# A change to a kernel

A Trainium2 kernel in Tile for eight cores. Each change is traced through the code before it is run; then its result is given, and at the end why.

## The inputs

From the reference program:

~~~python
kernel_name = 'mk_seq_postln_d1_jaxref_r8_73e5c8'
~~~

The reference program's inputs, by name, type and shape, before any split over the cores:

~~~text
L0_attn_x: bfloat16 [2, 1024, 256]
L0_attn_w_dkv: bfloat16 [256, 64]
L0_attn_w_kr: bfloat16 [256, 64]
L0_attn_w_uk: bfloat16 [64, 2048]
L0_attn_w_uv: bfloat16 [64, 2048]
L0_attn_w_dq: bfloat16 [256, 192]
L0_attn_w_qr: bfloat16 [192, 1024]
L0_attn_w_uq: bfloat16 [192, 2048]
L0_attn_w_o: bfloat16 [2048, 256]
L0_ffn_w1: bfloat16 [682, 256]
L0_ffn_w3: bfloat16 [682, 256]
L0_ffn_w2: bfloat16 [256, 682]
~~~

## The kernel

This version passes the check below. Lines that stand in the diff are not repeated here, as marked.

~~~python
# ... lines 1 to 4 stand in the diff
BF = mybir.dt.bfloat16
HF = mybir.dt.float16
F32 = mybir.dt.float32
ACT = mybir.ActivationFunctionType
ALU = mybir.AluOpType
# ... lines 10 to 71 stand in the diff
            for b in range(2):
# ... lines 73 to 153 stand in the diff
            sl = slice(j * 128, (j + 1) * 128)
            nc.tensor.matmul(ab[:, 0, 0:256], wqr[:, sl], cq[:, 0, :], start=True, stop=False)
# ... lines 156 to 276 stand in the diff
            nc.vector.bn_stats(st[:], src)
            nc.vector.bn_aggr(mv[:], st[:])
            ve = wp.tile([128, 1], F32, name="ve")
            nc.vector.tensor_scalar(out=ve[:], in0=mv[:, 1:2], scalar1=EPS, scalar2=None, op0=ALU.add)
# ... lines 281 to 325 stand in the diff
~~~

## The check

Each version is built for the chip and then run in the instruction-level simulator with its race detector on. The run must end, and the outputs must be finite and agree with the reference within bounds. A version can fail by a data race, a semaphore race, a deadlock, NaN or inf, wrong values, a read of memory that it has not written, or a refusal by the build. The simulator fills memory that was never written with NaN and refuses most reads of bytes that still belong to an earlier tile. Tile gives a tile its slot at its first write; tiles of one tag take their slots in the order in which the code first writes them, while other ready work may be reordered; a deadlock over slots is found when the kernel is built. The race detector takes semaphore waits and drains, with what follows from them, as order. Queue order serves between TensorE's matmuls and transposes, except in the row-tile case below; on another engine it does not order a compute instruction's write after an earlier compute instruction's read, whatever the distance. It also counts as data races, when nothing orders them, two engines on one PSUM bank and 32-partition quadrant, reads included; two matmuls from different row tiles of one tiling mode into one bank and quadrant; and two Pool instructions in which different Q7 cores both read or both write the same 16 partitions, the cores being counted from each operand's start partition. A wait on an engine's compute instruction covers its earlier compute instructions. Most reads of SBUF or PSUM bytes last written under another tensor's name are refused, padding included.

## Change 1, to the kernel above

~~~diff
--- before.py
+++ after.py
@@ -1,4 +1,6 @@
 import numpy as np
+import ml_dtypes
+from contextlib import ExitStack
 import concourse.bass as bass
 import concourse.tile as tile
 from concourse import mybir
@@ -10,62 +12,128 @@
 AX = mybir.AxisListType
 S = 1024
 D = 256
-H = 16
 TOK = 256
 HID = 682
-SHIFT = 58.0
+HS = 86
+SHIFT = 60.0
 SCALE = float(1.0 / np.sqrt(np.float32(192.0)))
 EPS = 1e-5
+ALL8 = ("core_a", "core_b", "hbm")
 def input_shard_spec():
-    return {"L0_attn_x": ("core_a", None, None)}
+    return {
+        "L0_attn_x": ("core_a", None, None),
+        "L0_attn_w_uq": (None, ALL8),
+        "L0_attn_w_uk": (None, ALL8),
+        "L0_attn_w_uv": (None, ALL8),
+        "L0_attn_w_o": (ALL8, None),
+        "L0_ffn_w2": (ALL8, None),
+    }
 def _tables():
     inv = 1.0 / 10000.0 ** (np.arange(0, 64, 2, dtype=np.float32) / 64.0)
     ang = np.arange(S, dtype=np.float32)[:, None] * inv[None, :].astype(np.float32)
-    c, s = np.cos(ang).T, np.sin(ang).T
-    cc = np.repeat(c, 2, axis=0)
-    ss = np.repeat(s, 2, axis=0)
+    cc = np.repeat(np.cos(ang).T, 2, axis=0)
+    ss = np.repeat(np.sin(ang).T, 2, axis=0)
     ss[0::2] *= -1.0
-    t = np.stack([np.concatenate([cc, cc]), np.concatenate([ss, ss])], axis=1)
-    return np.ascontiguousarray(t).astype(np.float32)
+    full = np.stack([np.concatenate([cc, cc]), np.concatenate([ss, ss])], axis=1)
+    keys = np.concatenate([full[0:64, :, 0:512], full[64:128, :, 512:1024]], axis=0)
+    return np.ascontiguousarray(full).astype(np.float16), np.ascontiguousarray(keys).astype(np.float16)
 def kernel(tc: tile.TileContext, ins: dict, outs: list) -> None:
     nc = tc.nc
     x = ins["L0_attn_x"]
     g = lambda n: ins["L0_attn_" + n]
     f = lambda n: ins["L0_ffn_" + n]
     out = outs[0]
-    pid = nc.sync.partition_id()
-    off = (pid % 4) * TOK
-    table = nc.inline_tensor(_tables().astype(np.float16), name="rope_tab")
-    eye = nc.inline_tensor(np.eye(128, dtype=np.float16), name="eye_tab")
-    from contextlib import ExitStack
+    groups = [list(range(8))]
+    full_np, keys_np = _tables()
+    table = nc.inline_tensor(full_np, name="rope_tab")
+    ktable = nc.inline_tensor(keys_np, name="rope_keys")
+    eye_h = nc.inline_tensor(np.eye(128, dtype=np.float16), name="eye_h")
+    eye_b = nc.inline_tensor(np.eye(128, dtype=ml_dtypes.bfloat16), name="eye_b")
+    mk = np.ones((8, 128), np.float32)
+    mk[7, 0:6] = 0.0
+    mask_t = nc.inline_tensor(mk, name="mask_t")
     with ExitStack() as es:
         cp = es.enter_context(tc.sbuf_pool(name="const", bufs=1))
         wp = es.enter_context(tc.sbuf_pool(name="work", bufs=2))
-        ppool = es.enter_context(tc.sbuf_pool(name="pt", bufs=3))
+        ppool = es.enter_context(tc.sbuf_pool(name="pt", bufs=4))
         psS = es.enter_context(tc.psum_pool(name="psS", bufs=2))
         psA = es.enter_context(tc.psum_pool(name="psA", bufs=1))
         psB = es.enter_context(tc.psum_pool(name="psB", bufs=1))
-        def ld(shape, src, name, dt=BF, eng=None):
-            t = cp.tile(shape, dt, name=name)
-            (eng or nc.sync).dma_start(out=t[:], in_=src)
-            return t
-        xb = ld([128, 8, 256], x[0].rearrange("(t p) d -> p t d", p=128), "xb")
-        wk = cp.tile([128, 2, 128], BF, name="wk")
-        nc.scalar.dma_start(out=wk[:, :, 0:64], in_=g("w_kr").rearrange("(c p) n -> p c n", p=128))
-        nc.scalar.dma_start(out=wk[:, :, 64:128], in_=g("w_dkv").rearrange("(c p) n -> p c n", p=128))
+        xb = [cp.tile([128, 4, 256], BF, name=f"xb{i}") for i in range(2)]
+        eyeb = cp.tile([128, 128], BF, name="eyeb")
+        eyeh = cp.tile([128, 128], HF, name="eyeh")
+        wuqs = cp.tile([128, 2, 256], BF, name="wuqs")
+        wuks = cp.tile([64, 256], BF, name="wuks")
+        wk = cp.tile([128, 2, 192], BF, name="wk")
         wdq = cp.tile([128, 2, 256], BF, name="wdq")
-        nc.scalar.dma_start(out=wdq[:, :, 0:192], in_=g("w_dq").rearrange("(c p) n -> p c n", p=128))
-        nc.scalar.dma_start(out=wdq[:, :, 192:256], in_=g("w_dq")[:, 128:192].rearrange("(c p) n -> p c n", p=128))
-        eyeh = ld([128, 128], eye[:, :], "eyeh", HF, nc.scalar)
-        tab = ld([128, 2, S], table[:, :, :], "tab", HF, nc.scalar)
-        xo = ld([128, 2, 256], x[0, bass.ds(off, TOK), :].rearrange("(t p) d -> p t d", p=128), "xo")
-        tabo = ld([128, 2, TOK], table[:, :, bass.ds(off, TOK)], "tabo", HF)
-        wqr = ld([128, 1024], g("w_qr")[0:128, :], "wqr")
+        kt = cp.tile([128, 2, 512], HF, name="kt")
+        qt = cp.tile([128, 2, TOK], HF, name="qt")
+        wqr = cp.tile([128, 1024], BF, name="wqr")
         wqr2 = cp.tile([128, 1024], BF, name="wqr2")
         wqr2r = cp.tile([128, 1024], BF, name="wqr2r")
+        wqrs = cp.tile([128, 1024], BF, name="wqrs")
+        wuvs = cp.tile([64, 256], BF, name="wuvs")
+        wos = cp.tile([128, 2, 256], BF, name="wos")
+        w13 = cp.tile([HS, 2, 256], BF, name="w13")
+        w2s = cp.tile([32, 688], BF, name="w2s")
+        xo = cp.tile([128, 2, 256], BF, name="xo")
+        mask = cp.tile([128, 1], F32, name="mask")
+        nc.sync.dma_start(out=xb[0][:], in_=x[0, 0:512].rearrange("(t p) d -> p t d", p=128))
+        nc.sync.dma_start(out=xb[1][:], in_=x[0, 512:1024].rearrange("(t p) d -> p t d", p=128))
+        nc.scalar.dma_start(out=eyeb[:], in_=eye_b[:, :])
+        nc.scalar.dma_start(out=wuqs[:, 0, :], in_=g("w_uq")[0:128, :])
+        nc.scalar.dma_start(out=wuqs[0:64, 1, :], in_=g("w_uq")[128:192, :])
+        nc.scalar.dma_start(out=wuqs[64:128, 1, :], in_=g("w_uq")[128:192, :])
+        nc.scalar.dma_start(out=wuks[:], in_=g("w_uk")[:, :])
+        nc.sync.dma_start(out=wk[:, :, 0:64], in_=g("w_kr").rearrange("(c p) n -> p c n", p=128))
+        nc.sync.dma_start(out=wk[:, :, 64:128], in_=g("w_dkv").rearrange("(c p) n -> p c n", p=128))
+        nc.scalar.dma_start(out=wdq[:, :, 0:192], in_=g("w_dq").rearrange("(c p) n -> p c n", p=128))
+        nc.sync.dma_start(out=wqr[:], in_=g("w_qr")[0:128, :])
+        nc.sync.dma_start(out=kt[:], in_=ktable[:, :, :])
         nc.sync.dma_start(out=wqr2[0:64, :], in_=g("w_qr")[128:192, :])
         nc.sync.dma_start(out=wqr2r[64:128, :], in_=g("w_qr")[128:192, :])
-        wqrs = cp.tile([128, 1024], BF, name="wqrs")
+        pid = nc.sync.partition_id()
+        off = (pid % 4) * TOK
+        nc.sync.dma_start(out=qt[:], in_=table[:, :, bass.ds(off, TOK)])
+        nc.sync.dma_start(out=eyeh[:], in_=eye_h[:, :])
+        nc.sync.dma_start(out=wuvs[:], in_=g("w_uv")[:, :])
+        nc.sync.dma_start(out=wos[:], in_=g("w_o").rearrange("(h p) n -> p h n", p=128))
+        hoff = nc.s_assert_within(pid * HS - (pid // 7) * 6, 0, HID - HS,
+                                  skip_runtime_bounds_check_because="pid <= 7, and pid // 7 takes the last slice back to HID - HS")
+        nc.gpsimd.memset(w2s[:, 602:608], 0.0)
+        for i, n in enumerate(("w1", "w3")):
+            nc.sync.dma_start(out=w13[:, i, :], in_=f(n)[bass.ds(hoff, HS), :])
+        nc.sync.dma_start(out=w2s[:, 0:602], in_=f("w2")[:, 0:602])
+        nc.sync.dma_start(out=w2s[:, 608:688], in_=f("w2")[:, 602:682])
+        nc.sync.dma_start(out=mask[:], in_=mask_t[bass.ds(pid, 1), :].rearrange("a p -> p a"))
+        nc.sync.dma_start(out=xo[:], in_=x[0, bass.ds(off, TOK), :].rearrange("(t p) d -> p t d", p=128))
+        mhalf = cp.tile([128, 1], F32, name="mhalf")
+        nc.gpsimd.memset(mhalf[:], -0.5)
+        ones = cp.tile([128, 128], F32, name="ones")
+        nc.gpsimd.memset(ones[:], 1.0)
+        nshift = cp.tile([128, 1], F32, name="nshift")
+        nc.gpsimd.memset(nshift[:], -SHIFT)
+        pid_pe = nc.tensor.partition_id()
+        off_pe = (pid_pe % 4) * TOK
+        wqk_all = cp.tile([128, 8, 256], HF, name="wqk_all")
+        wvo_all = cp.tile([128, 8, 256], HF, name="wvo_all")
+        wqk_own = cp.tile([128, 256], HF, name="wqk_own")
+        tT = cp.tile([128, 640], BF, name="tT")
+        p = psA.tile([128, 640], BF, name="ps_a")
+        for h in range(2):
+            for r in range(2):
+                nc.tensor.transpose(p[:, (h * 2 + r) * 128:(h * 2 + r + 1) * 128], wuqs[:, r, h * 128:(h + 1) * 128], eyeb[:])
+            nc.tensor.transpose(p[:, 512 + h * 64:576 + h * 64], wuks[:, h * 128:(h + 1) * 128], eyeb[0:64, 0:64])
+        nc.vector.tensor_copy(tT[:], p[:])
+        p = psB.tile([128, 2, 128], F32, name="ps_l")
+        for r in range(2):
+            for h in range(2):
+                nc.tensor.matmul(p[:, r, (1 - h) * 64:(2 - h) * 64], tT[:, (h * 2 + r) * 128:(h * 2 + r + 1) * 128],
+                                 tT[:, 512 + h * 64:576 + h * 64], start=True, stop=True)
+        nc.vector.tensor_copy(wqk_own[:], p[:].rearrange("p r n -> p (r n)"))
+        with tc.collective(replica_groups=groups, shared_outs=[wqk_all[:]], sems=1) as cc:
+            inc = cc.remote_dma_broadcast_einops(wqk_all[:], wqk_own[:], remote_sem=cc.sems[0], repeat="R p f -> S p R f")
+            cc.wait_inc(cc.sems[0], inc, acquire=[wqk_all[:]])
         def swap(dst, src, eng):
             d = dst.rearrange("p (i two) -> p i two", two=2)
             v = src.rearrange("p (i two) -> p i two", two=2)
@@ -73,81 +141,56 @@
                 eng.tensor_copy(d[:, :, b], v[:, :, 1 - b])
         wks = cp.tile([128, 2, 64], BF, name="wks")
         for c in range(2):
-            swap(wks[:, c, :], wk[:, c, 0:64], nc.vector)
-        for hf in range(4):
-            sl = slice(hf * 256, hf * 256 + 256)
+            swap(wks[:, c, :], wk[:, c, 0:64], nc.gpsimd)
+        nc.gpsimd.tensor_copy(wk[:, :, 128:192], wk[:, :, 64:128])
+        nc.gpsimd.tensor_copy(wdq[:, :, 192:256], wdq[:, :, 128:192])
+        for hf in range(2):
+            sl = slice(hf * 512, hf * 512 + 512)
             swap(wqrs[:, sl], wqr[:, sl], nc.gpsimd)
             swap(wqr2[64:128, sl], wqr2r[64:128, sl], nc.gpsimd)
-        wuq = ld([128, 2048], g("w_uq")[0:128, :], "wuq")
-        wuq2 = cp.tile([128, 8, 128], BF, name="wuq2")
-        rem = g("w_uq")[128:192, :].rearrange("r (j two c) -> two r j c", two=2, c=128)
-        nc.sync.dma_start(out=wuq2[0:64], in_=rem[0])
-        nc.sync.dma_start(out=wuq2[64:128], in_=rem[1])
-        wuk = ld([64, 2048], g("w_uk")[:, :], "wuk")
-        wuv = ld([64, 2048], g("w_uv")[:, :], "wuv")
-        wo = ld([128, 16, 256], g("w_o").rearrange("(h p) n -> p h n", p=128), "wo")
-        wn = []
-        for n in ("w1", "w3"):
-            t = cp.tile([128, 6, 256], BF, name=n + "n")
-            nc.gpsimd.memset(t[:, 5, :], 0.0)
-            nc.sync.dma_start(out=t[:, 0:5, :], in_=f(n)[0:640, :].rearrange("(c p) n -> p c n", p=128))
-            nc.sync.dma_start(out=t[0:42, 5, :], in_=f(n)[640:682, :])
-            wn.append(t)
-        w2n = ld([128, 2, HID], f("w2").rearrange("(c p) n -> p c n", p=128), "w2n")
-        wn.append(w2n)
-        eyeb = cp.tile([128, 128], BF, name="eyeb")
-        nc.vector.tensor_copy(eyeb[:], eyeh[:])
-        nshift = cp.tile([128, 1], F32, name="nshift")
-        nc.vector.memset(nshift[:], -SHIFT)
-        mhalf = cp.tile([128, 2], F32, name="mhalf")
-        nc.gpsimd.memset(mhalf[:], -0.5)
         xT = cp.tile([128, 2, S], BF, name="xT")
-        xoT = cp.tile([128, 2, TOK], BF, name="xoT")
-        for c in range(2):
-            p = psS.tile([128, 1024], BF, name="ps_s")
-            for t in range(8):
-                nc.tensor.transpose(p[:, t * 128:(t + 1) * 128], xb[:, t, c * 128:(c + 1) * 128], eyeb[:])
-            (nc.vector.tensor_copy if c == 0 else nc.scalar.copy)(xT[:, c, :], p[:])
-        p = psA.tile([128, 2, 256], BF, name="ps_a")
-        for c in range(2):
-            for t in range(2):
-                nc.tensor.transpose(p[:, c, t * 128:(t + 1) * 128], xo[:, t, c * 128:(c + 1) * 128], eyeb[:])
-        nc.vector.tensor_copy(xoT[:], p[:])
-        kn = cp.tile([128, S], HF, name="kn")
-        kf = cp.tile([128, S], HF, name="kf")
         for n in range(2):
-            sl = slice(n * 512, (n + 1) * 512)
-            pk = psS.tile([128, 2, 512], F32, name="ps_s")
-            for c in range(2):
-                nc.tensor.matmul(pk[:, 0, :], wk[:, c, :], xT[:, c, sl], start=c == 0, stop=c == 1)
-            for c in range(2):
-                nc.tensor.matmul(pk[0:64, 1, :], wks[:, c, :], xT[:, c, sl], start=c == 0, stop=c == 1)
-            ta = wp.tile([64, 2, 512], HF, name="kta")
-            nc.vector.tensor_tensor(out=ta[:], in0=pk[0:64], in1=tab[0:64, :, sl], op=ALU.mult)
-            nc.vector.tensor_tensor(out=kn[0:64, sl], in0=ta[:, 0], in1=ta[:, 1], op=ALU.add)
-            nc.scalar.copy(kn[64:128, sl], pk[64:128, 0, :])
-            nc.vector.tensor_copy(kf[0:64, sl], kn[64:128, sl])
-            nc.vector.tensor_copy(kf[64:128, sl], kn[0:64, sl])
-        v1 = cp.tile([128, 8, 65], HF, name="v1")
-        nc.gpsimd.memset(v1[:, :, 64:65], 1.0)
-        pv = psB.tile([128, 8, 64], F32, name="ps_l")
-        for t in range(8):
-            for c in range(2):
-                nc.tensor.matmul(pv[:, t, :], xT[:, c, t * 128:(t + 1) * 128], wk[:, c, 64:128], start=c == 0, stop=c == 1)
-        nc.scalar.copy(v1[:, :, 0:64], pv[:])
+            p = psS.tile([128, 2, 512], BF, name="ps_s")
+            for c in range(2):
+                for t in range(4):
+                    nc.tensor.transpose(p[:, c, t * 128:(t + 1) * 128], xb[n][:, t, c * 128:(c + 1) * 128], eyeb[:])
+            nc.vector.tensor_copy(xT[:, 0, n * 512:(n + 1) * 512], p[:, 0, :])
+            nc.scalar.copy(xT[:, 1, n * 512:(n + 1) * 512], p[:, 1, :])
         cq = cp.tile([128, 2, TOK], HF, name="cq")
         pc = psA.tile([128, 2, 256], F32, name="ps_a")
         for m in range(2):
             for c in range(2):
-                nc.tensor.matmul(pc[:, m, :], wdq[:, c, m * 128:(m + 1) * 128], xoT[:, c, :], start=c == 0, stop=c == 1)
+                nc.tensor.matmul(pc[:, m, :], wdq[:, c, m * 128:(m + 1) * 128], xT[:, c, bass.ds(off_pe, TOK)], start=c == 0, stop=c == 1)
         nc.vector.tensor_copy(cq[:], pc[:])
-        wukT = cp.tile([128, 16, 64], BF, name="wukT")
-        p = psS.tile([128, 16, 64], BF, name="ps_s")
-        for h in range(16):
-            nc.tensor.transpose(p[:, h, :], wuk[:, h * 128:(h + 1) * 128], eyeb[0:64, 0:64])
-        nc.scalar.copy(wukT[:], p[:])
+        kn = cp.tile([128, S], HF, name="kn")
+        kf = cp.tile([128, S], HF, name="kf")
+        pk = psS.tile([128, 2, 512], F32, name="ps_s")
+        for i, wsrc in enumerate((wk, wks)):
+            for c in range(2):
+                for n in range(2):
+                    nc.tensor.matmul(pk[n * 64:n * 64 + 64, i, :], wsrc[:, c, 0:64], xT[:, c, n * 512:(n + 1) * 512], start=c == 0, stop=c == 1)
+        pl = psS.tile([128, 2, 512], F32, name="ps_s")
+        for n in range(2):
+            for c in range(2):
+                nc.tensor.matmul(pl[:, n, :], wk[:, c, 64:192], xT[:, c, n * 512:(n + 1) * 512], start=c == 0, stop=c == 1)
+        ta = wp.tile([128, 2, 512], HF, name="kta")
+        nc.vector.tensor_tensor(out=ta[:], in0=pk[:], in1=kt[:], op=ALU.mult)
+        nc.scalar.copy(kn[64:128, :], pl[64:128].rearrange("p n k -> p (n k)"))
+        nc.vector.tensor_tensor(out=kn[0:64, 0:512], in0=ta[0:64, 0], in1=ta[0:64, 1], op=ALU.add)
+        nc.vector.tensor_tensor(out=kf[64:128, 512:1024], in0=ta[64:128, 0], in1=ta[64:128, 1], op=ALU.add)
+        nc.vector.tensor_copy(kn[0:64, 512:1024], kf[64:128, 512:1024])
+        nc.vector.tensor_copy(kf[64:128, 0:512], kn[0:64, 0:512])
+        nc.scalar.copy(kf[0:64, :], pl[0:64].rearrange("p n k -> p (n k)"))
+        v1 = cp.tile([128, 8, 65], HF, name="v1")
+        nc.gpsimd.memset(v1[:, :, 64:65], 1.0)
+        def values():
+            pv = psB.tile([128, 8, 64], F32, name="ps_l")
+            for t in range(8):
+                for c in range(2):
+                    nc.tensor.matmul(pv[:, t, :], xT[:, c, t * 128:(t + 1) * 128], wk[:, c, 64:128], start=c == 0, stop=c == 1)
+            nc.vector.tensor_copy(v1[:, :, 0:64], pv[:])
         olat = cp.tile([128, 2, 16, 64], HF, name="olat")
-        lsum = cp.tile([128, 16, 2], F32, name="lsum")
+        lsum = cp.tile([128, 2, 16], F32, name="lsum")
         qs = {}
         def qprep(j):
             ab = psA.tile([128, 2, 512], F32, name="ps_a")
@@ -156,121 +199,101 @@
             nc.tensor.matmul(ab[:, 1, 0:256], wqrs[:, sl], cq[:, 0, :], start=True, stop=False)
             nc.tensor.matmul(ab[:, 0, 0:256], wqr2[0:64, sl], cq[0:64, 1, :], start=False, stop=True)
             nc.tensor.matmul(ab[:, 1, 0:256], wqr2[64:128, sl], cq[64:128, 1, :], start=False, stop=True)
-            for i in range(2):
-                hh = 2 * j + i
-                nc.tensor.matmul(ab[:, i, 256:512], wuq[:, hh * 128:(hh + 1) * 128], cq[:, 0, :], start=True, stop=False)
-            for i in range(2):
-                r = slice(i * 64, i * 64 + 64)
-                nc.tensor.matmul(ab[:, i, 256:512], wuq2[r, j, :], cq[r, 1, :], start=False, stop=True)
-            qn = wp.tile([128, 2, 256], HF, name="qn")
-            nc.vector.tensor_copy(qn[:], ab[:, :, 256:512])
-            ta = wp.tile([128, 2, 256], HF, name="qta")
-            nc.vector.tensor_tensor(out=ta[:], in0=ab[:, :, 0:256], in1=tabo[:], op=ALU.mult)
-            pl = psB.tile([128, 256], F32, name="ps_l")
-            nc.tensor.matmul(pl[64:128, :], wukT[:, 2 * j, :], qn[:, 0, :], start=True, stop=True)
-            nc.tensor.matmul(pl[0:64, :], wukT[:, 2 * j + 1, :], qn[:, 1, :], start=True, stop=True)
-            q = wp.tile([128, 2, 256], HF, name="q", bufs=3)
-            nc.gpsimd.tensor_tensor(out=q[0:64, 0, :], in0=ta[0:64, 0, :], in1=ta[0:64, 1, :], op=ALU.add)
-            nc.gpsimd.tensor_tensor(out=q[64:128, 1, :], in0=ta[64:128, 0, :], in1=ta[64:128, 1, :], op=ALU.add)
-            nc.vector.tensor_copy(q[64:128, 0, :], pl[64:128, :])
-            nc.vector.tensor_copy(q[0:64, 1, :], pl[0:64, :])
+            pq = psB.tile([128, 256], F32, name="ps_l")
+            nc.tensor.matmul(pq[:], wqk_all[:, j, 0:128], cq[:, 0, :], start=True, stop=False)
+            nc.tensor.matmul(pq[:], wqk_all[0:64, j, 128:256], cq[0:64, 1, :], start=False, stop=True)
+            tq = wp.tile([128, 2, 256], HF, name="qta")
+            nc.vector.tensor_tensor(out=tq[:], in0=ab[:, :, 0:256], in1=qt[:], op=ALU.mult)
+            q = cp.tile([128, 2, 256], HF, name=f"q{j}")
+            nc.gpsimd.tensor_tensor(out=q[0:64, 0, :], in0=tq[0:64, 0, :], in1=tq[0:64, 1, :], op=ALU.add)
+            nc.gpsimd.tensor_tensor(out=q[64:128, 1, :], in0=tq[64:128, 0, :], in1=tq[64:128, 1, :], op=ALU.add)
+            nc.vector.tensor_copy(q[64:128, 0, :], pq[64:128, :])
+            nc.vector.tensor_copy(q[0:64, 1, :], pq[0:64, :])
             qs[j] = q
         pts = {}
-        def scores(h):
+        def scores(h, b):
             q = qs[h // 2]
             k = kn if h % 2 == 0 else kf
-            pt = ppool.tile([128, 8, 256], BF, name="ptile")
-            for half in range(2):
-                ps = psS.tile([128, 4, 256], F32, name="ps_s")
-                for i in range(4):
-                    kb = half * 4 + i
-                    nc.tensor.matmul(ps[:, i, :], k[:, kb * 128:(kb + 1) * 128], q[:, h % 2, :], start=True, stop=True)
-                nc.scalar.activation(pt[:, half * 4:half * 4 + 4, :], ps[:], ACT.Exp, bias=nshift[:], scale=SCALE)
+            pt = ppool.tile([128, 8, 128], BF, name="ptile")
+            ps = psS.tile([128, 8, 128], F32, name="ps_s")
+            for kb in range(8):
+                nc.tensor.matmul(ps[:, kb, :], k[:, kb * 128:(kb + 1) * 128], q[:, h % 2, b * 128:(b + 1) * 128], start=True, stop=True)
+            nc.scalar.activation(pt[:], ps[:], ACT.Exp, bias=nshift[:], scale=SCALE)
             pts[h] = pt
-        def pvmm(j):
-            po = psB.tile([128, 4, 65], F32, name="ps_o")
+        def pvmm(j, b):
+            po = psB.tile([128, 2, 65], F32, name="ps_o")
             for i in range(2):
                 pt = pts.pop(2 * j + i)
-                for qb in range(2):
-                    for kb in range(8):
-                        nc.tensor.matmul(po[:, i * 2 + qb, :], pt[:, kb, qb * 128:(qb + 1) * 128], v1[:, kb, :], start=kb == 0, stop=kb == 7)
-            ls = lsum[:, 2 * j:2 * j + 2, :]
-            nc.vector.tensor_copy(ls, po[:, :, 64].rearrange("p (i b) -> p i b", i=2))
-            rc = wp.tile([128, 4], F32, name="rc")
-            nc.vector.reciprocal(rc[:], po[:, :, 64])
-            nc.vector.tensor_tensor(
-                out=olat[:, :, 2 * j:2 * j + 2, :].rearrange("p b i l -> p i b l"),
-                in0=po[:, :, 0:64].rearrange("p (i b) l -> p i b l", i=2),
-                in1=rc[:].rearrange("p (i b) -> p i b", i=2).unsqueeze(3).to_broadcast([128, 2, 2, 64]),
-                op=ALU.mult)
-        qprep(0)
-        for j in range(8):
-            scores(2 * j)
-            if j + 1 < 8:
-                qprep(j + 1)
-            scores(2 * j + 1)
-            if j > 0:
-                pvmm(j - 1)
-        pvmm(7)
-        wuvT = cp.tile([128, 16, 64], BF, name="wuvT")
-        p = psS.tile([128, 16, 64], BF, name="ps_s")
-        for h in range(16):
-            nc.tensor.transpose(p[:, h, :], wuv[:, h * 128:(h + 1) * 128], eyeb[0:64, 0:64])
-        nc.vector.tensor_copy(wuvT[:], p[:])
-        wvo = cp.tile([128, 8, 256], HF, name="wvo")
-        for j in range(8):
-            p = psA.tile([128, 256], F32, name="ps_a")
+                for kb in range(8):
+                    nc.tensor.matmul(po[:, i, :], pt[:, kb, :], v1[:, kb, :], start=kb == 0, stop=kb == 7)
+            nc.vector.tensor_copy(lsum[:, b, 2 * j:2 * j + 2], po[:, :, 64])
+            rc = wp.tile([128, 2], F32, name="rc")
+            nc.vector.reciprocal(rc[:], lsum[:, b, 2 * j:2 * j + 2])
+            nc.vector.tensor_tensor(out=olat[:, b, 2 * j:2 * j + 2, :], in0=po[:, :, 0:64],
+                                    in1=rc[:].unsqueeze(2).to_broadcast([128, 2, 64]), op=ALU.mult)
+        sc = cp.tile([128, 8], F32, name="sc")
+        neg = cp.tile([128, 3], F32, name="neg")
+        part = cp.tile([128, 3], F32, name="part")
+        part_all = cp.tile([128, 8, 3], F32, name="part_all")
+        ffn_own = cp.tile([128, 536], BF, name="ffn_own")
+        ffn_all = cp.tile([128, 8, 536], BF, name="ffn_all")
+        w13T = cp.tile([128, 4, 688], BF, name="w13T")
+        def prep_wvo():
+            wuvT = cp.tile([128, 128], BF, name="wuvT")
+            p = psB.tile([128, 128], BF, name="ps_o")
+            for h in range(2):
+                nc.tensor.transpose(p[:, h * 64:h * 64 + 64], wuvs[:, h * 128:(h + 1) * 128], eyeb[0:64, 0:64])
+            nc.vector.tensor_copy(wuvT[:], p[:])
+            p = psB.tile([128, 256], F32, name="ps_o")
+            for h in range(2):
+                nc.tensor.matmul(p[h * 64:h * 64 + 64, :], wuvT[:, h * 64:h * 64 + 64], wos[:, h, :], start=True, stop=True)
+            wvo_own = cp.tile([128, 256], HF, name="wvo_own")
+            nc.vector.tensor_copy(wvo_own[:], p[:])
+            nc.gpsimd.memset(part[:], 0.0)
+            with nc.allow_low_precision(reason="fp32 sums"):
+                for i in range(2):
+                    nc.vector.tensor_reduce(part[0:HS, i:i + 1], w13[:, i, :], axis=AX.X, op=ALU.add, apply_absolute_value=True)
+                nc.vector.tensor_reduce(part[0:32, 2:3], w2s[:], axis=AX.X, op=ALU.add, apply_absolute_value=True)
+            nc.vector.tensor_scalar(out=part[:, 0:2], in0=part[:, 0:2], scalar1=mask[:, 0:1], scalar2=None, op0=ALU.mult)
+            with tc.collective(replica_groups=groups, shared_outs=[wvo_all[:], part_all[:]], sems=1) as cc:
+                inc = cc.remote_dma_broadcast_einops(wvo_all[:], wvo_own[:], remote_sem=cc.sems[0], repeat="R p f -> S p R f")
+                inc += cc.remote_dma_broadcast_einops(part_all[:], part[:], remote_sem=cc.sems[0], repeat="R p f -> S p R f")
+                cc.wait_inc(cc.sems[0], inc, acquire=[wvo_all[:], part_all[:]])
+        def prep_ffn():
+            tot = wp.tile([128, 3], F32, name="tot")
+            nc.vector.tensor_reduce(tot[:], part_all[:].rearrange("p r k -> p k r"), axis=AX.X, op=ALU.add)
+            p3 = psB.tile([128, 3], F32, name="ps_o")
+            nc.tensor.matmul(p3[:], ones[:], tot[:], start=True, stop=True)
+            nc.vector.tensor_scalar(out=sc[:, 0:3], in0=p3[:], scalar1=1.0 / (HID * D), scalar2=None, op0=ALU.mult)
+            nc.vector.tensor_scalar(out=sc[:, 3:6], in0=sc[:, 0:3], scalar1=0.5, scalar2=None, op0=ALU.mult)
+            nc.vector.tensor_scalar(out=neg[:], in0=sc[:, 0:3], scalar1=-0.5, scalar2=None, op0=ALU.mult)
+            nc.vector.tensor_tensor(out=sc[:, 6:7], in0=sc[:, 0:1], in1=sc[:, 1:2], op=ALU.mult)
+            nc.vector.tensor_tensor(out=sc[:, 6:7], in0=sc[:, 6:7], in1=sc[:, 5:6], op=ALU.mult)
+            q13 = cp.tile([HS, 2, 256], BF, name="q13")
+            q2 = cp.tile([32, 688], BF, name="q2")
+            for i, (src, dst, n) in enumerate(((w13[:, 0, :], q13[:, 0, :], HS), (w13[:, 1, :], q13[:, 1, :], HS), (w2s[:], q2[:], 32))):
+                lo = wp.tile([128, 688], BF, name="lo")
+                m = src.shape[1]
+                nc.vector.tensor_scalar(out=lo[0:n, 0:m], in0=src, scalar1=neg[0:n, i:i + 1], scalar2=None, op0=ALU.is_lt)
+                nc.vector.tensor_scalar(out=dst, in0=src, scalar1=sc[0:n, 3 + i:4 + i], scalar2=None, op0=ALU.is_gt)
+                nc.vector.tensor_tensor(out=dst, in0=dst, in1=lo[0:n, 0:m], op=ALU.subtract)
+            p = psB.tile([128, 4, HS], BF, name="ps_o")
             for i in range(2):
-                nc.tensor.matmul(p[i * 64:i * 64 + 64, :], wuvT[:, 2 * j + i, :], wo[:, 2 * j + i, :], start=True, stop=True)
-            nc.vector.tensor_copy(wvo[:, j, :], p[:])
-        part = cp.tile([128, 3], F32, name="part")
-        ones = cp.tile([128, 128], F32, name="ones")
-        nc.gpsimd.memset(ones[:], 1.0)
-        for i, t in enumerate(wn):
-            nc.vector.tensor_reduce(part[:, i:i + 1], t[:].rearrange("p a b -> p (a b)"), axis=AX.X, op=ALU.add, apply_absolute_value=True)
-        psum3 = psB.tile([128, 3], F32, name="ps_l")
-        nc.tensor.matmul(psum3[:], ones[:], part[:], start=True, stop=True)
-        sc = cp.tile([128, 8], F32, name="sc")
-        nc.vector.tensor_scalar(out=sc[:, 0:3], in0=psum3[:], scalar1=1.0 / (HID * D), scalar2=None, op0=ALU.mult)
-        nc.vector.tensor_scalar(out=sc[:, 3:6], in0=sc[:, 0:3], scalar1=0.5, scalar2=None, op0=ALU.mult)
-        neg = cp.tile([128, 3], F32, name="neg")
-        nc.vector.tensor_scalar(out=neg[:], in0=sc[:, 0:3], scalar1=-0.5, scalar2=None, op0=ALU.mult)
-        nc.vector.tensor_tensor(out=sc[:, 6:7], in0=sc[:, 0:1], in1=sc[:, 1:2], op=ALU.mult)
-        nc.vector.tensor_tensor(out=sc[:, 6:7], in0=sc[:, 6:7], in1=sc[:, 5:6], op=ALU.mult)
-        wq = []
-        for i, t in enumerate(wn):
-            n = 1536 if i < 2 else 2 * HID
-            fl = t[:].rearrange("p a b -> p (a b)")
-            b_ = wp.tile([128, 1536], BF, name="junk")
-            nc.vector.tensor_scalar(out=b_[:, 0:n], in0=fl, scalar1=neg[:, i:i + 1], scalar2=None, op0=ALU.is_lt)
-            a_ = cp.tile([128, n], BF, name=f"wq{i}")
-            nc.vector.tensor_scalar(out=a_[:], in0=fl, scalar1=sc[:, 3 + i:4 + i], scalar2=None, op0=ALU.is_gt)
-            nc.vector.tensor_tensor(out=a_[:], in0=a_[:], in1=b_[:, 0:n], op=ALU.subtract)
-            wq.append(a_)
-        w13T = []
-        for i in range(2):
-            src = wq[i][:].rearrange("p (a b) -> p a b", a=6)
-            d = cp.tile([128, 2, 768], BF, name=f"wT{i}")
-            for c in range(2):
-                p = psS.tile([128, 1024], BF, name="ps_s")
-                for k in range(6):
-                    nc.tensor.transpose(p[:, k * 128:(k + 1) * 128], src[:, k, c * 128:(c + 1) * 128], eyeb[:])
-                nc.vector.tensor_copy(d[:, c, :], p[:, 0:768])
-            w13T.append(d)
-        w2T = cp.tile([128, 6, 256], BF, name="w2T")
-        src = wq[2][:].rearrange("p (a b) -> p a b", a=2)
-        for k in range(6):
-            m = min(128, HID - k * 128)
-            p = psS.tile([128, 256], BF, name="ps_s")
-            for c in range(2):
-                nc.tensor.transpose(p[0:m, c * 128:(c + 1) * 128], src[:, c, k * 128:k * 128 + m], eyeb[:])
-            nc.scalar.copy(w2T[0:m, k, :], p[0:m, :])
-        oT = cp.tile([128, 8, 256], HF, name="oT")
-        for qb in range(2):
-            p = psS.tile([128, 8, 128], HF, name="ps_s")
-            for j in range(8):
-                nc.tensor.transpose(p[:, j, :], olat[:, qb, 2 * j:2 * j + 2, :].rearrange("p h l -> p (h l)"), eyeh[:])
-            nc.vector.tensor_copy(oT[:, :, qb * 128:(qb + 1) * 128], p[:])
+                for c in range(2):
+                    nc.tensor.transpose(p[:, c * 2 + i, :], q13[:, i, c * 128:(c + 1) * 128], eyeb[0:HS, 0:HS])
+            nc.vector.tensor_copy(ffn_own[:, 0:344], p[:].rearrange("p a b -> p (a b)"))
+            p = psB.tile([128, 6, 32], BF, name="ps_o")
+            for k in range(6):
+                m = min(128, 688 - k * 128)
+                nc.tensor.transpose(p[0:m, k, :], q2[:, k * 128:k * 128 + m], eyeb[0:32, 0:32])
+            nc.gpsimd.memset(ffn_own[:, 504:536], 0.0)
+            nc.vector.tensor_copy(ffn_own[:, 344:504], p[:, 0:5, :].rearrange("p a b -> p (a b)"))
+            nc.vector.tensor_copy(ffn_own[0:48, 504:536], p[0:48, 5, :])
+            with tc.collective(replica_groups=groups, shared_outs=[ffn_all[:]], sems=1) as cc:
+                inc = cc.remote_dma_broadcast_einops(ffn_all[:], ffn_own[:], remote_sem=cc.sems[0], repeat="R p f -> S p R f")
+                cc.wait_inc(cc.sems[0], inc, acquire=[ffn_all[:]])
+            for a in range(4):
+                nc.gpsimd.tensor_copy(w13T[:, a, :].rearrange("p (r h) -> p r h", r=8), ffn_all[:, :, a * HS:(a + 1) * HS])
         def layernorm(dst, src):
             st = wp.tile([128, 6], F32, name="st")
             mv = wp.tile([128, 2], F32, name="mv")
@@ -281,45 +304,74 @@
             rs = wp.tile([128, 1], F32, name="rs")
             nc.gpsimd.tensor_tensor(out=rs[:], in0=ve[:], in1=mhalf[:, 0:1], op=ALU.pow)
             nc.vector.tensor_scalar(out=dst, in0=src, scalar1=mv[:, 0:1], scalar2=rs[:], op0=ALU.subtract, op1=ALU.mult)
-        x1 = cp.tile([128, 2, 256], F32, name="x1")
-        x1h = cp.tile([128, 2, 256], HF, name="x1h")
-        x1T = cp.tile([128, 2, 256], HF, name="x1T")
-        for qb in range(2):
+        every = [cp.tile([128, 8, 256], BF, name=f"every{b}") for b in range(2)]
+        def tail(b):
+            oT = wp.tile([128, 8, 128], HF, name="oT")
+            p = psA.tile([128, 8, 128], HF, name="ps_a")
+            for j in range(8):
+                nc.tensor.transpose(p[:, j, :], olat[:, b, 2 * j:2 * j + 2, :].rearrange("p h l -> p (h l)"), eyeh[:])
+            nc.vector.tensor_copy(oT[:], p[:])
             p = psA.tile([128, 256], F32, name="ps_a")
             for j in range(8):
-                nc.tensor.matmul(p[:], oT[:, j, qb * 128:(qb + 1) * 128], wvo[:, j, :], start=j == 0, stop=j == 7)
+                nc.tensor.matmul(p[:], oT[:, j, :], wvo_all[:, j, :], start=j == 0, stop=j == 7)
             xa = wp.tile([128, 256], F32, name="xa")
-            nc.vector.tensor_tensor(out=xa[:], in0=p[:], in1=xo[:, qb, :], op=ALU.add)
-            layernorm(x1[:, qb, :], xa[:])
-            nc.vector.tensor_copy(x1h[:, qb, :], x1[:, qb, :])
+            nc.vector.tensor_tensor(out=xa[:], in0=p[:], in1=xo[:, b, :], op=ALU.add)
+            x1 = wp.tile([128, 256], F32, name="x1")
+            layernorm(x1[:], xa[:])
+            x1h = wp.tile([128, 256], HF, name="x1h")
+            nc.vector.tensor_copy(x1h[:], x1[:])
+            x1T = wp.tile([128, 2, 128], HF, name="x1T")
             p = psB.tile([128, 2, 128], HF, name="ps_l")
             for c in range(2):
-                nc.tensor.transpose(p[:, c, :], x1h[:, qb, c * 128:(c + 1) * 128], eyeh[:])
-            nc.vector.tensor_copy(x1T[:, :, qb * 128:(qb + 1) * 128], p[:])
-        gT = cp.tile([128, 6, 256], BF, name="gT")
-        for k in range(6):
-            m = min(128, HID - k * 128)
-            p = psS.tile([128, 2, 512], F32, name="ps_s")
-            for i in range(2):
-                for c in range(2):
-                    nc.tensor.matmul(p[0:m, i, 0:256], w13T[i][:, c, k * 128:k * 128 + m], x1T[:, c, :], start=c == 0, stop=c == 1)
-            th = wp.tile([128, 256], F32, name="th")
-            nc.scalar.activation(th[0:m], p[0:m, 0, 0:256], ACT.Tanh, scale=sc[0:m, 3:4])
-            nc.vector.scalar_tensor_tensor(out=th[0:m], in0=th[0:m], scalar=1.0, in1=p[0:m, 0, 0:256], op0=ALU.add, op1=ALU.mult)
-            nc.vector.tensor_tensor(out=gT[0:m, k, :], in0=th[0:m], in1=p[0:m, 1, 0:256], op=ALU.mult)
-        y = cp.tile([128, 2, 256], BF, name="y")
-        for qb in range(2):
-            p = psA.tile([128, 256], F32, name="ps_a")
+                nc.tensor.transpose(p[:, c, :], x1h[:, c * 128:(c + 1) * 128], eyeh[:])
+            nc.vector.tensor_copy(x1T[:], p[:])
+            gT = wp.tile([128, 6, 128], BF, name="gT")
+            th = wp.tile([128, 6, 128], F32, name="th")
+            for half in range(2):
+                p = psA.tile([128, 2, 512], F32, name="ps_a")
+                for kk in range(3):
+                    k = half * 3 + kk
+                    m = min(128, 688 - k * 128)
+                    for i in range(2):
+                        for c in range(2):
+                            nc.tensor.matmul(p[0:m, i, kk * 128:(kk + 1) * 128], w13T[:, c * 2 + i, k * 128:k * 128 + m], x1T[:, c, :], start=c == 0, stop=c == 1)
+                for (lo, hi, m) in ((0, 3, 128),) if half == 0 else ((0, 2, 128), (2, 3, 48)):
+                    hs = slice(half * 3 + lo, half * 3 + hi)
+                    h1 = p[0:m, 0, lo * 128:hi * 128].rearrange("p (k t) -> p k t", t=128)
+                    h3 = p[0:m, 1, lo * 128:hi * 128].rearrange("p (k t) -> p k t", t=128)
+                    nc.scalar.activation(th[0:m, hs, :], h1, ACT.Tanh, scale=sc[0:m, 3:4])
+                    nc.vector.scalar_tensor_tensor(out=th[0:m, hs, :], in0=th[0:m, hs, :], scalar=1.0, in1=h1, op0=ALU.add, op1=ALU.mult)
+                    nc.vector.tensor_tensor(out=gT[0:m, hs, :], in0=th[0:m, hs, :], in1=h3, op=ALU.mult)
+            p = psB.tile([128, 256], F32, name="ps_l")
             for k in range(6):
-                m = min(128, HID - k * 128)
-                nc.tensor.matmul(p[:], gT[0:m, k, qb * 128:(qb + 1) * 128], w2T[0:m, k, :], start=k == 0, stop=k == 5)
+                m = min(128, 688 - k * 128)
+                nc.tensor.matmul(p[:], gT[0:m, k, :], ffn_all[0:m, :, 344 + k * 32:376 + k * 32], start=k == 0, stop=k == 5)
             xa = wp.tile([128, 256], F32, name="xa")
-            nc.vector.scalar_tensor_tensor(out=xa[:], in0=p[:], scalar=sc[:, 6:7], in1=x1[:, qb, :], op0=ALU.mult, op1=ALU.add)
-            layernorm(y[:, qb, :], xa[:])
-        every = cp.tile([128, 8, 512], BF, name="every")
-        with tc.collective(replica_groups=[list(range(8))], shared_outs=[every[:]], sems=1) as cc:
-            (recv,) = cc.sems
-            cc.remote_dma_broadcast_einops(every[:], y[:].rearrange("p b n -> p (b n)"), remote_sem=recv, repeat="R p f -> S p R f")
-            cc.wait_inc(recv, 16, acquire=[every[:]])
-        nc.sync.dma_start(out=out[:, :, :].flatten_outer_dims().rearrange("(r b p) n -> p r b n", r=8, b=2),
-                          in_=every[:].rearrange("p r (b n) -> p r b n", b=2))
+            nc.vector.scalar_tensor_tensor(out=xa[:], in0=p[:], scalar=sc[:, 6:7], in1=x1[:], op0=ALU.mult, op1=ALU.add)
+            y = cp.tile([128, 256], BF, name=f"y{b}")
+            layernorm(y[:], xa[:])
+            with tc.collective(replica_groups=groups, shared_outs=[every[b][:]], sems=1) as cc:
+                inc = cc.remote_dma_broadcast_einops(every[b][:], y[:], remote_sem=cc.sems[0], repeat="R p f -> S p R f")
+                cc.wait_inc(cc.sems[0], inc, acquire=[every[b][:]])
+            nc.sync.dma_start(out=out[:, :, :].flatten_outer_dims().rearrange("(r b p) n -> b p r n", r=8, b=2)[b], in_=every[b][:])
+        qprep(0)
+        values()
+        for j in range(8):
+            scores(2 * j, 0)
+            if j + 1 < 8:
+                qprep(j + 1)
+            scores(2 * j + 1, 0)
+            if j > 0:
+                pvmm(j - 1, 0)
+            if j == 2:
+                prep_wvo()
+            if j == 4:
+                prep_ffn()
+        for j in range(8):
+            scores(2 * j, 1)
+            scores(2 * j + 1, 1)
+            pvmm((j - 1) % 8, 0 if j == 0 else 1)
+            if j == 1:
+                tail(0)
+        pvmm(7, 1)
+        tail(1)
~~~

### Trace

1. Hunks in order.
   - Head: `HS = 86`, `SHIFT = 60.0`, shard specs for five weights, and a key table `keys`.
   - Pools: `ptile` gets 4 buffers. Loads become shards, with new `w13`, `w2s`, `mask` and `hoff`.
   - Prologue: `tT`, `wqk_own`, and a broadcast into `wqk_all`.
   - Swaps move to Pool. `xT`, `cq` (dynamic PE slice), `kn`/`kf` and `values` are rewritten.
   - `qprep` takes `pq` from `wqk_all`. `scores` and `pvmm` gain a token half `b`.
   - `prep_wvo` and `prep_ffn` each broadcast. `tail(b)` does a half and broadcasts `every[b]`.

2. PSUM space. `ps_s` is at most `[128, 2, 512]` F32, 4 KiB, two banks, times 2 buffers: 4 banks. `ps_a` is 2 banks. `ps_l` is at most 2048 bytes and `ps_o` at most 1024 bytes: one bank each. The sum is 8 of 8, so it fits. SBUF constants are tens of KiB against about 208, so no total is needed.

3. Is `wqk_own` the right product? `wuqs[:, r, h*128:...]` transposed gives [head dim, rank], and `wuks` transposed gives [head dim, 64]. The matmul gives [rank, latent]. Head h=0 goes to columns 64:128 and h=1 to 0:64. In `qprep`, `pq` partitions 64:128 are then head 2j and 0:64 head 2j+1. The copies `q[64:128, 0, :]` and `q[0:64, 1, :]` take exactly those. Columns of `tT`: h=0, r=0 at 0:128 up to h=1, r=1 at 384:512, then 512:576 and 576:640. All 640 are written before the copy.

4. Accumulation in `pq`: the first matmul has K=128 and start, the second takes `wqk_all[0:64, j, 128:256]` with `cq[0:64, 1, :]`. `wdq` columns 128:192 hold ranks 128 to 191, so `cq[0:64, 1]` is ranks 128 to 191. One group, one bank. Do two row tiles of one mode meet? Only one K=64 matmul goes to that bank; the 64:128 row tile goes to `ab[:, 1]`, another bank.

5. Keys. `pk[n*64:n*64+64, i, :]` with starts at c=0 for n=0 and n=1: the two groups are open together in one bank. The Trainium skill's PSUM page says that a first matmul clears bits over the bank times the quadrants it writes; n=0 holds quadrants 0 and 1, n=1 holds 2 and 3. They do not disturb each other. `kt` holds positions 0:512 on partitions 0:64 and 512:1024 on 64:128, as `pk` does. `kn[0:64]` gets 0:512 from `ta` and 512:1024 from `kf[64:128]`; `kf[64:128, 0:512]` comes from `kn`. The latents come from `pl`, whose two halves are equal because `wk[:, :, 128:192]` is copied first. Both tiles are full.

6. One bank under two engines: `p` `[128, 2, 512]` BF is 2 KiB per partition, so `p[:, 0, :]` on VectorE and `p[:, 1, :]` on ScalarE share a bank. Can they collide? Both are accesses of one tile, and Tile orders any pair of two engines on one bank of a tensor. The same holds in `tail`, where the Tanh of slice (2, 3, 48) reads bank 0 while VectorE reads `h1` of (0, 2, 128). That costs time only.

7. `cq`: `xT[:, c, bass.ds(off_pe, TOK)]` with offsets 0, 256, 512 or 768, end at most 1024, from a PE-owned `partition_id`. In bounds. Whether the builder takes a register offset on a moving operand is not in the printed lines; nothing there speaks against it.

8. Hidden shards. `hoff` for pid 0 is 0, for pid 6 is 516, for pid 7 is 602-6=596, and 596+86=682. Rank 7's rows 0 to 5 repeat 596 to 601 and sit at padded indices 602 to 607. `w2s[:, 602:608]` is memset to 0 and 608:688 takes columns 602:682, so padded 608 is real 602. The repeats meet zero weights. For the mean, `mk[7, 0:6] = 0.0` removes them. Is all of `w2s` written? 602 + 6 + 80 = 688: yes. `part` is memset whole before the partial reductions.

9. `prep_ffn`. The `tot` matmul with `ones` sums over 128 partitions, divided by `HID * D`. The transposes write 86 BF columns at byte offsets 0, 172, 344, 516: even counts on 4-byte starts, so the word-pair rule of the Trainium skill's PSUM page is kept. For k=5, m=48, and only `p[0:48, 5, :]` is read; the rest of `ffn_own[:, 504:536]` is the memset. Columns: 344 + 160 + 32 = 536. `w13T[:, c * 2 + i, r*86+h]` agrees with the order `c * 2 + i` in `p`. `ffn_all[0:m, :, 344+k*32:376+k*32]` yields 8×32=256 output columns in rank order.

10. Slots of `ptile`, four. Loop 1, j=0 holds h 0, 1. At j=1, h 2, 3 fill four, then `pvmm(0, 0)` frees two. At j=7, h 14, 15 are left after `pvmm(6, 0)`. Second loop, j=0: h 0, 1 with b=1 make four, and `pvmm(7, 0)` pops 14, 15. j=1: `pvmm(0, 1)`. The last, `pvmm(7, 1)`, empties the dictionary. No tile waits for its own successor. `q0` to `q7` are constants, so the second pass reads live data.

11. `tail(0)` at j=1 needs all of `olat[:, 0]`; head pair 7 was written by `pvmm(7, 0)` at j=0. `wvo_all` came at j=2 and `ffn_all` at j=4 of loop 1. `ps_a` and `ps_l` are free of `qprep` by then. `xa` twice, `x1`, `th` and `gT` once per tail with two buffers: no cycle. In `gT`, partitions 48:128 of k=5 are unwritten, but the last matmul takes `gT[0:48, 5]`.

12. Pool. New copies and memsets start at partition 0; the pieces of `wqr2` and `q` start at 64. No Pool operand is in PSUM: `w13T` copies read SBUF.

13. Collectives: five, each with its own `sems=1` and destination. `prep_wvo` sums two increments, `inc +=`, before one wait, so the wait is met only by both. Sources `wqk_own`, `wvo_own`, `part`, `ffn_own`, `y0` and `y1` are never rewritten. All cores issue them in one order, so no cycle across cores shows. How the builder recycles a semaphore among collectives is not printed.

14. Numbers: exp with shift 60 instead of 58 cancels in the quotient; FP32 and BF have room for a factor of e^-2. The output map `(r b p)` with `[b]` puts row r*256+b*128+p, matching `xo`. The shard order of `ALL8` against pid cannot be read off; with `core_a` leading, it agrees with `pid % 4` inside a batch.

15. Weighing. No fault follows from a printed line. What remains is builder behaviour: `pid // 7`, the `mask` column load, semaphores over five collectives, and the mesh order. The riskiest new access is the padded hidden range 602:608, closed by `nc.gpsimd.memset(w2s[:, 602:608], 0.0)` with the mask row. The forecast is that the version passes.

Verdict before the run: it passes the check (chance of passing: 77 in 100).

### Result

The version deadlocked.

~~~text
concourse.bass_interp.DeadlockException: Deadlock detected!
Tile ptile_699 (needed by I-709, InstActivation from kernel.py::221) is waiting for a slot of tag 'ptile' (without tag= or offset=, a tile's tag is its name) of pool 'pt' (bufs=4); all of that tag's slots are held by ptile_536, ptile_562, ptile_641, ptile_667.
Tile ps_s_758 (needed by I-759, InstMatmult from kernel.py::220) is waiting for a slot of tag 'ps_s' (without tag= or offset=, a tile's tag is its name) of pool 'psS' (bufs=2); all of that tag's slots are held by ps_s_700, ps_s_726.
Tile q2_604 (needed by I-615, InstTensorScalarPtr from kernel.py::278) is waiting for a slot of tag 'q2' (without tag= or offset=, a tile's tag is its name) of pool 'const' (bufs=1); all of that tag's slots are held by q2_363.
If the tiles on a line above must be live at the same time, raise bufs= for their tag or give some of them another tag.
Core 0, ins I-616, InstTensorTensor from kernel.py::279 deadlocked waiting for instruction I-615, InstTensorScalarPtr from kernel.py::278 to complete in instruction I-616
Core 0, ins I-624, InstMatmult from kernel.py::288 deadlocked waiting for instruction I-616, InstTensorTensor from kernel.py::279 to complete in instruction I-624
Core 0, ins I-625, InstMatmult from kernel.py::288 deadlocked waiting for instruction I-616, InstTensorTensor from kernel.py::279 to complete in instruction I-625
Core 0, ins I-625, InstMatmult from kernel.py::288 deadlocked waiting for instruction I-624, InstMatmult from kernel.py::288 to start in instruction I-625
Core 0, ins I-626, InstMatmult from kernel.py::288 deadlocked waiting for instruction I-624, InstMatmult from kernel.py::288 to start in instruction I-626
Core 0, ins I-627, InstMatmult from kernel.py::288 deadlocked waiting for instruction I-626, InstMatmult fr
~~~

## Trying a fix

A tile's tag is its name, and pool `const` has one buffer per tag. The added `name=f"q{j}"` yields `q2` at j=2, and the added `name="q2"` in `prep_ffn` names it again. q2_363 is the query tile, read until `scores(4, 1)` and `scores(5, 1)`; q2_604 is the quantised weight, first written by I-615. I-616 waits for I-615, and the transposes from I-624 wait for I-616. `pvmm(4, 0)` takes `ps_o` behind them, so heads 8 to 11 keep all four `ptile` slots. Head 12 waits as ptile_699, head 14 as ps_s_758, and the reads that would free q2_363 come later still. The message is cut at I-627. Both tiles must be live together, so they need separate tags. More buffers would serve but reserve larger slots. `q13` meets no `q{j}`, and no other printed `const` name is repeated by a live tile.

~~~diff
--- before.py
+++ after.py
@@ -271,5 +271,5 @@
             nc.vector.tensor_tensor(out=sc[:, 6:7], in0=sc[:, 6:7], in1=sc[:, 5:6], op=ALU.mult)
             q13 = cp.tile([HS, 2, 256], BF, name="q13")
-            q2 = cp.tile([32, 688], BF, name="q2")
+            q2 = cp.tile([32, 688], BF, name="w2quant")
             for i, (src, dst, n) in enumerate(((w13[:, 0, :], q13[:, 0, :], HS), (w13[:, 1, :], q13[:, 1, :], HS), (w2s[:], q2[:], 32))):
                 lo = wp.tile([128, 688], BF, name="lo")
~~~

The weight tile gets its own slot, so I-615 no longer waits for the second pass, and `ps_o`, `ptile` and `ps_s` advance in code order. The new slot takes 1376 bytes per partition, small against about 208 KiB; PSUM stays at eight banks. The deadlock stopped the earlier run, so a race, the mesh order of `ALL8` or a numerical fault could still appear. None follows from the printed lines. Chance of passing: 85 in 100.

The patched version passed the check.

The run confirms that separate tags remove the deadlock, and no second fault showed; the patched version was not run on a chip. The patch cures the fault and adds no order. It gives up only SBUF: the new slot takes 1376 bytes, but the old shared slot shrinks from 1376 to 1024, so the net growth is 1024. Renaming the tiles of `name=f"q{j}"` would mend it as well.

## Why change 1 failed

The deciding rule is in the message itself: "without tag= or offset=, a tile's tag is its name". Tiles of one tag in one pool share its slots, whatever Python variable or function made them, and `const` has `bufs=1`.

Before the change the queries were named `q`, in pool `work` with `bufs=3`, and the quantised weights were `wq0` to `wq2` in `const`. The names differed, and the scores of each query came before any weight was quantised.

On a chip. The build stops while the instructions are being ordered, so no program exists and nothing reaches a chip.

The trace in hindsight. Step 10 is false: "`q0` to `q7` are constants, so the second pass reads live data." It assumed that each of those names had a slot to itself. Step 9 walked through `prep_ffn` and its transposes of `q2` without comparing that name with `f"q{j}"`. Both names, the pool and `scores(2 * j, 1)` are printed.

Step 10 also said "No tile waits for its own successor", after counting `ptile` only against pops. It left out that `pvmm(4, 0)` queues for `ps_o` behind `prep_ffn`. Step 11's "no cycle" covered only the tail's tiles. Step 15's "No fault follows from a printed line" is false for the same reason, and so is the forecast built on it. The builder behaviour and mesh order that step 15 doubted stood unchanged in the patched version, which passed.

Step 13 speaks of a wait after `inc +=`. By default `cc.wait_inc` executes nothing; later accesses to the buffers in `acquire=` wait.

To carry over. When a change adds or renames tiles, compare their tags, by default their names, with all others in the same pool, and expand every value of an f-string. For a match in a `bufs=1` pool, check that every read and write of the earlier tile can run without anything that waits for the later tile's first write, as it can when it comes earlier in the code and waits on nothing later. With `bufs=N` the same must hold for at least one of the tiles that hold the tag's N slots.
